# Drain of the software pipeline: softmax of the last tile shared between Scalar and Vector engines, and the closing work of the last three tiles reordered

A Trainium2 kernel in raw Bass, reviewed for correctness before it was run.

## The reference

~~~python
import numpy as np
import jax
import jax.numpy as jnp
def _softmax(x, axis=-1):
    return jax.nn.softmax(x, axis=axis)
def _gelu(x):
    return jax.nn.gelu(x, approximate=True)
def _silu(x):
    return jax.nn.silu(x)
def _sigmoid(x):
    return jax.nn.sigmoid(x)
def _layernorm(x, axis=-1, eps=1e-05):
    m = jnp.mean(x, axis=axis, keepdims=True)
    v = jnp.var(x, axis=axis, keepdims=True)
    return (x - m) / jnp.sqrt(v + eps)
def _scatter_add(tgt, idx, src, axis=0):
    return tgt.at[idx].add(src)
def _segment_sum(src, seg, n):
    return jax.ops.segment_sum(src, seg, n)
kernel_name = 'mk_xattn_ffn_d1_seqx_r8_f614dd'
def setup_inputs(seed: int=0):
    np.random.seed(seed)
    _w = jnp.asarray
    def _rec_inputs():
        import jax
        import jax.numpy as jnp
        _rk = jax.random.key(seed)
        x = -0.0003929 + 0.9999 * jax.random.normal(jax.random.fold_in(_rk, 1), (16, 64, 512), jnp.float32)
        _lenS = 64 - jax.random.randint(jax.random.fold_in(_rk, 7), (16,), 0, max(1, 64 // 4) + 1, jnp.int32)
        _lenS2 = 64 - jax.random.randint(jax.random.fold_in(_rk, 8), (16,), 0, max(1, 64 // 4) + 1, jnp.int32)
        _ctx_4096P = jax.random.normal(jax.random.fold_in(_rk, 11), (16, 16, 512), jnp.float32)
        _ctx_4096c = jax.random.dirichlet(jax.random.fold_in(_rk, 511), 0.3 * jnp.ones((16,), jnp.float32), (16, 64))
        _ctx_4096t = jnp.einsum('bsk,bkd->bsd', _ctx_4096c, _ctx_4096P)
        _ctx_4096t = _ctx_4096t * jax.lax.rsqrt(jnp.mean(jnp.square(_ctx_4096t)) + 1e-12) * 0.953939
        ctx_4096 = 2.81802e-05 + 1.00001 * (_ctx_4096t + 0.3 * jax.random.normal(jax.random.fold_in(_rk, 611), (16, 64, 512), jnp.float32))
        itok_BxS2_0_2047 = jax.random.randint(jax.random.fold_in(_rk, 12), (16, 64), 0, 256, jnp.int32)
        return (x, ctx_4096, itok_BxS2_0_2047)
    x, ctx_4096, itok_BxS2_0_2047 = _rec_inputs()
    def _L0_xattn_setup():
        import jax, jax.numpy as jnp
        import numpy as np
        HIDDEN = 512
        N_HEADS = 32
        N_KV_HEADS = 8
        HEAD_DIM = HIDDEN // N_HEADS
        N_REP = N_HEADS // N_KV_HEADS
        ROPE_THETA = 10000.0
        B, S = (2, 256)
        def _rotate_half(x):
            x1, x2 = jnp.split(x, 2, axis=-1)
            return jnp.concatenate((-x2, x1), axis=-1)
        def _rope_cos_sin(position_ids):
            inv_freq = 1.0 / ROPE_THETA ** (jnp.arange(0, HEAD_DIM, 2, dtype=jnp.float32) / HEAD_DIM)
            freqs = position_ids[..., None].astype(jnp.float32) * inv_freq
            emb = jnp.concatenate((freqs, freqs), axis=-1)
            return (jnp.cos(emb)[:, None, :, :], jnp.sin(emb)[:, None, :, :])
        key = jax.random.key(seed)
        ks = jax.random.split(key, 9)
        sc = 1.0 / np.sqrt(HIDDEN)
        query = jax.random.normal(ks[0], (B, S, HIDDEN), jnp.float32)
        key_t = jax.random.normal(ks[1], (B, S, HIDDEN), jnp.float32)
        value = jax.random.normal(ks[2], (B, S, HIDDEN), jnp.float32)
        position_ids = jnp.sort(jax.random.randint(ks[3], (B, S), 0, S), axis=-1)
        Wq = jax.random.normal(ks[4], (HIDDEN, N_HEADS * HEAD_DIM), jnp.float32) * sc
        Wk = jax.random.normal(ks[5], (HIDDEN, N_KV_HEADS * HEAD_DIM), jnp.float32) * sc
        Wv = jax.random.normal(ks[6], (HIDDEN, N_KV_HEADS * HEAD_DIM), jnp.float32) * sc
        Wo = jax.random.normal(ks[7], (N_HEADS * HEAD_DIM, HIDDEN), jnp.float32) * sc
        return {'query': query, 'key': key_t, 'value': value, 'position_ids': position_ids, 'Wq': Wq, 'Wk': Wk, 'Wv': Wv, 'Wo': Wo}
    _L0_xattn_all = _L0_xattn_setup()
    _L0_xattn_in = {k: v for k, v in _L0_xattn_all.items() if k in ('Wq', 'Wk', 'Wv', 'Wo')}
    del _L0_xattn_all
    def _L0_ffn_setup():
        import jax, jax.numpy as jnp
        import numpy as np
        IN_F = 512
        OUT_F = 512
        RANK = 8
        NUM_EXPERTS = 64
        TOP_K = 16
        ROUTER_DIM = 16
        ALPHA = 32
        SCALING = ALPHA / TOP_K
        BOTTLENECK = NUM_EXPERTS * RANK
        key = jax.random.key(seed)
        ks = jax.random.split(key, 5)
        x = jax.random.normal(ks[0], (4, 512, IN_F), dtype=jnp.float32)
        bound_a = float(np.sqrt(6.0 / IN_F))
        A_w = jax.random.uniform(ks[1], (BOTTLENECK, IN_F), jnp.float32, -bound_a, bound_a)
        B_w = jax.random.normal(ks[2], (OUT_F, BOTTLENECK), dtype=jnp.float32) * 0.02
        Wq_w = jax.random.normal(ks[3], (ROUTER_DIM, IN_F), dtype=jnp.float32) * 0.02
        keys = jax.random.normal(ks[4], (NUM_EXPERTS, ROUTER_DIM), dtype=jnp.float32) * 0.01
        return {'x': x, 'A_w': A_w, 'B_w': B_w, 'Wq_w': Wq_w, 'keys': keys}
    _L0_ffn_all = _L0_ffn_setup()
    _L0_ffn_in = {k: v for k, v in _L0_ffn_all.items() if k in ('A_w', 'B_w', 'Wq_w', 'keys')}
    del _L0_ffn_all
    return {'x': x, 'ctx_4096': ctx_4096, 'itok_BxS2_0_2047': itok_BxS2_0_2047, 'L0_xattn_Wq': _L0_xattn_in['Wq'], 'L0_xattn_Wk': _L0_xattn_in['Wk'], 'L0_xattn_Wv': _L0_xattn_in['Wv'], 'L0_xattn_Wo': _L0_xattn_in['Wo'], 'L0_ffn_A_w': _L0_ffn_in['A_w'], 'L0_ffn_B_w': _L0_ffn_in['B_w'], 'L0_ffn_Wq_w': _L0_ffn_in['Wq_w'], 'L0_ffn_keys': _L0_ffn_in['keys']}
def reference(x, ctx_4096, itok_BxS2_0_2047, L0_xattn_Wq, L0_xattn_Wk, L0_xattn_Wv, L0_xattn_Wo, L0_ffn_A_w, L0_ffn_B_w, L0_ffn_Wq_w, L0_ffn_keys):
    import jax
    import jax.numpy as jnp
    def _L0_xattn_ref(query, key, value, position_ids, Wq, Wk, Wv, Wo):
        import jax, jax.numpy as jnp
        import numpy as np
        HIDDEN = 512
        N_HEADS = 32
        N_KV_HEADS = 8
        HEAD_DIM = HIDDEN // N_HEADS
        N_REP = N_HEADS // N_KV_HEADS
        ROPE_THETA = 10000.0
        B, S = (2, 256)
        def _rotate_half(x):
            x1, x2 = jnp.split(x, 2, axis=-1)
            return jnp.concatenate((-x2, x1), axis=-1)
        def _rope_cos_sin(position_ids):
            inv_freq = 1.0 / ROPE_THETA ** (jnp.arange(0, HEAD_DIM, 2, dtype=jnp.float32) / HEAD_DIM)
            freqs = position_ids[..., None].astype(jnp.float32) * inv_freq
            emb = jnp.concatenate((freqs, freqs), axis=-1)
            return (jnp.cos(emb)[:, None, :, :], jnp.sin(emb)[:, None, :, :])
        nb, q_len, _ = query.shape
        q = jnp.einsum('bse,ef->bsf', query, Wq).reshape(nb, q_len, N_HEADS, HEAD_DIM).transpose(0, 2, 1, 3)
        k = jnp.einsum('bse,ef->bsf', key, Wk).reshape(nb, q_len, N_KV_HEADS, HEAD_DIM).transpose(0, 2, 1, 3)
        v = jnp.einsum('bse,ef->bsf', value, Wv).reshape(nb, q_len, N_KV_HEADS, HEAD_DIM).transpose(0, 2, 1, 3)
        cos, sin = _rope_cos_sin(position_ids)
        q = q * cos + _rotate_half(q) * sin
        k = k * cos + _rotate_half(k) * sin
        k = jnp.repeat(k, N_REP, axis=1)
        v = jnp.repeat(v, N_REP, axis=1)
        scale = 1.0 / jnp.sqrt(jnp.asarray(HEAD_DIM, q.dtype))
        scores = jnp.einsum('bhqd,bhkd->bhqk', q, k) * scale
        probs = jax.nn.softmax(scores, axis=-1)
        ctx = jnp.einsum('bhqk,bhkd->bhqd', probs, v)
        ctx = ctx.transpose(0, 2, 1, 3).reshape(nb, q_len, N_HEADS * HEAD_DIM)
        return jnp.einsum('bsf,fe->bse', ctx, Wo)
    def _L0_ffn_ref(x, A_w, B_w, Wq_w, keys):
        import jax, jax.numpy as jnp
        import numpy as np
        IN_F = 512
        OUT_F = 512
        RANK = 8
        NUM_EXPERTS = 64
        TOP_K = 16
        ROUTER_DIM = 16
        ALPHA = 32
        SCALING = ALPHA / TOP_K
        BOTTLENECK = NUM_EXPERTS * RANK
        q = jnp.einsum('bsd,rd->bsr', x, Wq_w)
        scores = jnp.einsum('bsr,er->bse', q, keys)
        top_vals, top_idx = jax.lax.top_k(scores, TOP_K)
        top_w = jax.nn.softmax(top_vals, axis=-1)
        gate = jnp.sum(jax.nn.one_hot(top_idx, NUM_EXPERTS, dtype=top_w.dtype) * top_w[..., None], axis=-2)
        z = jnp.einsum('bsd,nd->bsn', x, A_w)
        z = z.reshape(*z.shape[:-1], NUM_EXPERTS, RANK)
        z_gated = (z * gate[..., None]).reshape(*z.shape[:-2], BOTTLENECK)
        out = jnp.einsum('bsn,on->bso', z_gated, B_w) * SCALING
        return out
    x = x + _L0_xattn_ref(_layernorm(x, axis=-1), ctx_4096, ctx_4096, itok_BxS2_0_2047, L0_xattn_Wq, L0_xattn_Wk, L0_xattn_Wv, L0_xattn_Wo)
    x = x + _L0_ffn_ref(_layernorm(x, axis=-1), L0_ffn_A_w, L0_ffn_B_w, L0_ffn_Wq_w, L0_ffn_keys)
    return x
_drawn_inputs = setup_inputs
def setup_inputs(seed=0):
    import zlib
    import numpy as np
    out = dict(_drawn_inputs(seed))
    spreads = {}
    factors = {}
    for name, (base, spread) in spreads.items():
        noise = np.random.default_rng([zlib.crc32(name.encode()), seed]).standard_normal(out[name].shape)
        drawn = base * np.exp(spread * noise) if base else spread * noise
        out[name] = jnp.asarray(drawn.astype(out[name].dtype))
    for name, factor in factors.items():
        out[name] = (out[name] * factor).astype(out[name].dtype)
    return out
~~~

## The kernel before

This version passed the check below.

Parts that the change does not touch are left out, as marked.

~~~python
import numpy as np
import concourse.bass as bass
from concourse import mybir
from contextlib import ExitStack
F32 = mybir.dt.float32
F32R = mybir.dt.float32r
I32 = mybir.dt.int32
ALU = mybir.AluOpType
ACT = mybir.ActivationFunctionType
AX = mybir.AxisListType
P = 128
BATCH = 64
D = 512
DK = D // P
HD = 16
KVH = 8
REP = 4
PAIRS = KVH // 2
KV = KVH * HD
E = 64
RANK = 8
TOP = 16
ROUTER = 16
AM = E + D
HALF = AM // 2
E0 = (HALF - E) // RANK
TOKENS = 1024
T = TOKENS // P
U = 4
EPS = 1e-5
SCALE = float(HD) ** -0.5
GATE_SCALE = 32 / TOP
STEPS = 12
WARM = 10
TAKEN = -3.0e38
MAGIC = 1.5 * 2.0 ** 23
TWO_PI = 2 * np.pi
PI_A = float(np.round(TWO_PI * 2 ** 8) / 2 ** 8)
PI_B = float(np.round((TWO_PI - PI_A) * 2 ** 20) / 2 ** 20)
PI_C = float(np.float32(TWO_PI - PI_A - PI_B))
PI_LOW = float(np.nextafter(np.float32(np.pi), np.float32(0)))
# ... lines 42 to 47 left out
def build(nc, x, xT, cT, pos, wq, wkv, wo, aT, router, bT, out):
    ctx = ExitStack()
    with ctx:
        def sb(name, shape, dt=F32):
            return ctx.enter_context(nc.sbuf_tensor(name, shape, dt))
        def pb(name, shape):
            return ctx.enter_context(nc.psum_tensor(name, shape, F32))
        def sem(name):
            return ctx.enter_context(nc.semaphore(name))
# ... lines 57 to 68 left out
        am_hi, am_lo = sb("am_hi", [P, DK, AM], F32R), sb("am_lo", [P, DK, AM], F32R)
        b_hi, b_lo = sb("b_hi", [P, DK, D], F32R), sb("b_lo", [P, DK, D], F32R)
        b_sb = wq_sb
        warm = sb("warm", [P, D], mybir.dt.bfloat16)
# ... lines 73 to 92 left out
        kT_hi, kT_lo = sb("kT_hi", [P, P], F32R), sb("kT_lo", [P, P], F32R)
        qT_hi, qT_lo = sb("qT_hi", [P, 2, REP, BATCH], F32R), sb("qT_lo", [P, 2, REP, BATCH], F32R)
        k_bd_hi = sb("k_bd_hi", [P, 2, KVH, BATCH], F32R)
        k_bd_lo = sb("k_bd_lo", [P, 2, KVH, BATCH], F32R)
        v_bd = sb("v_bd", [P, 2, PAIRS, 2 * HD])
        neg_top = sb("neg_top", [P, U, KVH])
        e_un = sb("e_un", [P, 2, D])
        sums = sb("sums", [P, U, KVH])
        inv = sb("inv", [P, U, KVH])
        prob = sb("prob", [P, 2, D])
        pT = sb("pT", [P, 2, PAIRS, REP * BATCH])
        oT_hi = sb("oT_hi", [P, REP, 2, BATCH], F32R)
        oT_lo = sb("oT_lo", [P, REP, 2, BATCH], F32R)
        bn2, mv2, ve2, rstd2 = sb("bn2", [P, 6]), sb("mv2", [P, 2]), sb("ve2", [P, 1]), sb("rstd2", [P, 1])
        x2, x2_last = sb("x2", [P, D]), sb("x2_last", [P, D])
        x2T_hi, x2T_lo = sb("x2T_hi", [P, DK, P], F32R), sb("x2T_lo", [P, DK, P], F32R)
        s_sb, s_a, s_b = sb("s_sb", [P, E]), sb("s_a", [P, E]), sb("s_b", [P, E])
        top_a, top_b = sb("top_a", [P, 8]), sb("top_b", [P, 8])
        neg_max, e_sum, e_inv, g_scale = (sb(n, [P, 1]) for n in ("neg_max", "e_sum", "e_inv", "g_scale"))
        e_sb, e_top, gate = sb("e_sb", [P, E]), sb("e_top", [P, E]), sb("gate", [P, E])
        zg = sb("zg", [P, D])
        zT_hi, zT_lo = sb("zT_hi", [P, DK, P], F32R), sb("zT_lo", [P, DK, P], F32R)
        res = sb("res", [P, D])
        ps_s = pb("ps_s", [P, 2, D])
        ps_d = pb("ps_d", [P, D])
        ps_o = pb("ps_o", [P, 2, REP * BATCH])
        ps_w0, ps_w1 = pb("ps_w0", [P, D]), pb("ps_w1", [P, D])
        ps_t0, ps_t1 = pb("ps_t0", [P, D]), pb("ps_t1", [P, D])
        MEAN_A, MEAN_B = ps_w1[:, 0:HALF], ps_d[:, 0:HALF]
        ROUTE = ps_o[:].rearrange("p b n -> p (b n)")[:, 0:DK * E]
        def is_last(t):
            return isinstance(t, int) and t == T - 1
        def x2_of(t):
            return x2_last if is_last(t) else x2
        def y_bank(t):
            return ps_s[:, 0, :] if is_last(t) else ps_w1[:]
        def z_bank(t, half):
            if is_last(t):
                return (ps_d[:], ps_o[:].rearrange("p b n -> p (b n)"))[half]
            return (ps_w1[:], ps_w0[:])[half]
        def out_bank(t):
            return ps_w1[:] if is_last(t) else ps_w0[:]
        ld = {n: sem("ld_" + n) for n in ("c", "x", "xnat0", "xnat", "pos", "wkv", "wo", "am",
                                           "router", "b")}
        ld_wq = [sem(f"ld_wq{k}") for k in range(DK)]
        warm_ok = sem("warm_ok")
# ... lines 139 to 158 left out
        k_rot = sem("k_rot")
        v_st_ok = sem("v_st_ok")
        q_rot = sem("q_rot")
        q_r_ok = sem("q_r_ok")
        kT_ps, qT_ps = sem("kT_ps"), sem("qT_ps")
        kT_hi_ok, kT_lo_ok = sem("kT_hi_ok"), sem("kT_lo_ok")
        qT_hi_ok, qT_lo_ok = sem("qT_hi_ok"), sem("qT_lo_ok")
        k_bd_ok = sem("k_bd_ok")
        v_bd_ok = sem("v_bd_ok")
        s_ps = sem("s_ps")
        max_ok = sem("max_ok")
        exp_ok = sem("exp_ok")
        inv_ok = sem("inv_ok")
        prob_ok = sem("prob_ok")
        pT_ps = sem("pT_ps")
        pT_ok = sem("pT_ok")
        o_ps = sem("o_ps")
        oT_hi_ok, oT_lo_ok = sem("oT_hi_ok"), sem("oT_lo_ok")
        y_ps = sem("y_ps")
        x2_ok = sem("x2_ok")
        stat2 = sem("stat2")
        rstd2_ok = sem("rstd2_ok")
        x2T_ps, x2T_hi_ok, x2T_lo_ok = sem("x2T_ps"), sem("x2T_hi_ok"), sem("x2T_lo_ok")
        z_ps = sem("z_ps")
        s_ok = sem("s_ok")
        top_step = sem("top_step")
        e_ok = sem("e_ok")
        zg_ok = sem("zg_ok")
        zT_ps, zT_hi_ok, zT_lo_ok = sem("zT_ps"), sem("zT_hi_ok"), sem("zT_lo_ok")
        out_ps = sem("out_ps")
        res_ok = sem("res_ok")
        stored = sem("stored")
        block = ctx.enter_context(nc.Block())
        def pipeline(eng, step, finish):
            def tiles(i):
                return [t if t >= 0 else None for t in (i + 1, i, i - 1, i - 2)]
            for i in (-1, 0, 1, 2):
                step(*tiles(i))
# ... lines 197 to 200 left out
        def _(sp):
# ... lines 202 to 218 left out
            def store_tile(t):
                sp.wait_ge(res_ok, t + 1)
                sp.dma_start(out[t], res[:]).then_inc(stored, 16)
            load_tile(1)
            sp.wait_ge(wq_h, DK)
# ... lines 224 to 235 left out
        def _(pool):
# ... lines 237 to 257 left out
            def normalise(a, u):
# ... lines 259 to 261 left out
                pool.tensor_tensor(prob[:, u % 2, :].rearrange("p (h k) -> p h k", h=KVH),
                                   e_un[:, u % 2, :].rearrange("p (h k) -> p h k", h=KVH),
                                   inv[:, u, :].unsqueeze(2).broadcast_to([P, KVH, BATCH]),
                                   ALU.mult).then_inc(prob_ok, 1)
            def c_low(p):
                pool.wait_ge(c_hi_ok, nth(1, p, 1))
# ... lines 268 to 280 left out
            def deviation2(f):
                pool.wait_ge(stat2, nth(3, f, 3))
                if later(f):
                    pool.wait_ge(top_step, nth(STEPS, f, 0))
# ... lines 285 to 342 left out
        def _(act):
# ... lines 344 to 354 left out
            for c in range(2):
                act.activation(cs[:, :, 8 * c:8 * c + 8], abs_r[:], ACT.Sin, scale=-1.0,
                               bias=half_pi[:]).then_inc(cs_ok, 1)
            def exps(a, u, heads=range(KVH)):
                act.wait_ge(max_ok, nth(U, a, u + 1))
                if later(a) or u >= 2:
                    act.wait_ge(prob_ok, nth(U, a, u - 1))
                for h in heads:
                    c = slice(BATCH * h, BATCH * (h + 1))
                    last = act.activation(e_un[:, u % 2, c], ps_s[:, u % 2, c], ACT.Exp,
                                          bias=neg_top[:, u, h:h + 1], accum_out=sums[:, u, h:h + 1])
                if h == KVH - 1:
                    last.then_inc(exp_ok, 1)
            def turned(a, u):
                act.wait_ge(pT_ps, nth(U, a, u + 1))
                b, rp = u // 2, u % 2
                if later(a):
                    act.wait_ge(o_ps, nth(2, a, b - 1))
                act.activation(pT[:, b, :, P * rp:P * (rp + 1)],
                               ps_d[:].rearrange("p (g q) -> p g q", g=PAIRS), ACT.Copy).then_inc(pT_ok, 1)
            def o_high(a, b):
                act.wait_ge(o_ps, nth(2, a, b + 1))
                if later(a):
                    act.wait_ge(y_ps, nth(1, a, 0))
                act.activation(oT_hi[:, :, b, :], ps_o[:, b, :].rearrange("p (r q) -> p r q", r=REP),
                               ACT.Copy).then_inc(oT_hi_ok, 1)
# ... lines 381 to 386 left out
            def x_high(p):
# ... lines 388 to 391 left out
                act.activation(xT_hi[:], xT_in[:], ACT.Copy).then_inc(x_hi_ok, 1)
            def value_blocks(a):
                act.wait_ge(v_st_ok, nth(1, a, 1))
                if later(a):
                    act.wait_ge(o_ps, nth(2, a, 0))
                else:
                    act.wait_ge(mask_step, 3)
                for b in range(2):
                    for h in range(2):
                        act.activation(
                            v_bd[BATCH * h:BATCH * (h + 1), b, :, HD * h:HD * (h + 1)],
                            v_st[BATCH * b:BATCH * (b + 1), :]
                            .rearrange("p (g h d) -> p g h d", g=PAIRS, h=2)[:, :, h, :],
                            ACT.Copy).then_inc(v_bd_ok, 1)
# ... lines 406 to 416 left out
            def q_high(p):
# ... lines 418 to 420 left out
                act.activation(qT_hi[:].rearrange("p b r q -> p r b q"),
                               ps_t0[:].rearrange("p (r b q) -> p r b q", r=REP, b=2),
                               ACT.Copy).then_inc(qT_hi_ok, 1)
            def x2_high(f):
                act.wait_ge(x2T_ps, nth(1, f, 1))
                if later(f):
# ... lines 427 to 434 left out
            def expert_exps(f):
                act.wait_ge(s_ok, nth(1, f, 1))
                act.wait_ge(rstd2_ok, nth(1, f, 1))
                act.wait_ge(top_step, nth(STEPS, f, 3))
                act.activation(e_sb[:], s_sb[:], ACT.Exp, scale=rstd2[:], bias=neg_max[:]).then_inc(e_ok, 1)
            def z_high(g):
                act.wait_ge(zT_ps, nth(1, g, 1))
                act.activation(zT_hi[:], ps_t1[:].rearrange("p (k q) -> p k q", k=DK), ACT.Copy)\
                   .then_inc(zT_hi_ok, 1)
            def step(p, a, f, g):
                if first(p):
# ... lines 446 to 458 left out
                    q_high(p)
                    return
                c_high(p)
                if first(a):
                    x_high(p)
                if f is not None:
                    o_high(f, 1)
                if g is not None:
                    z_high(g)
                exps(a, 0)
                value_blocks(a)
                values_out(p)
                exps(a, 1)
                k_high(p)
                turned(a, 0)
                if later(a):
                    x_high(p)
                exps(a, 2)
                turned(a, 1)
                exps(a, 3, range(KVH // 2))
                if f is not None:
                    x2_high(f)
                exps(a, 3, range(KVH // 2, KVH))
                if first(a):
                    q_high(p)
                turned(a, 2)
                o_high(a, 0)
                if f is not None:
                    expert_scores(f)
                turned(a, 3)
                if later(a):
                    q_high(p)
                if f is not None:
                    expert_exps(f)
            def finish(p, a, f, g):
                exps(a, 0)
                z_high(g)
                o_high(f, 1)
                exps(a, 1)
                turned(a, 0)
                value_blocks(a)
                exps(a, 2)
                turned(a, 1)
                exps(a, 3)
                turned(a, 2)
                o_high(a, 0)
                turned(a, 3)
                o_high(a, 1)
                x2_high(f)
                expert_scores(f)
                expert_exps(f)
                x2_high(a)
                expert_scores(a)
                z_high(f)
                expert_exps(a)
                z_high(a)
            pipeline(act, step, finish)
        @block.vector
        def _(dve):
            dve.memset(warm[:], 0.0).then_inc(warm_ok, 1)
            dve.wait_ge(ld["pos"], 16)
# ... lines 520 to 522 left out
            J = HD // 2
            dve.tensor_tensor(ang[:], pos_f[:].unsqueeze(2).broadcast_to([P, T, J]),
                              freq[:].unsqueeze(1).broadcast_to([P, T, J]), ALU.mult).then_inc(rope_step, 1)
            dve.wait_ge(rope_step, 2)
            dve.tensor_scalar(turns[:], ang[:], float(1 / TWO_PI), MAGIC, ALU.mult, ALU.add).then_inc(rope_step, 1)
            dve.wait_ge(rope_step, 3)
            dve.tensor_scalar(turns[:], turns[:], MAGIC, None, ALU.subtract).then_inc(rope_step, 1)
            dve.wait_ge(rope_step, 4)
            for n, (part, src) in enumerate(((PI_A, ang[:]), (PI_B, rem[:, 0]), (PI_C, rem[:, 1]))):
                dve.scalar_tensor_tensor(rem[:, n], turns[:], -part, src, ALU.mult, ALU.add)\
                   .then_inc(rope_step, 1)
                dve.wait_ge(rope_step, 5 + n)
# ... lines 535 to 549 left out
            def am_centre(cols, mean, n):
                dve.wait_ge(mean_am, n)
                for k in range(DK):
                    dve.tensor_tensor(am_sb[:, k, cols], am_sb[:, k, cols], mean, ALU.subtract)\
                       .then_inc(am_cent, 1)
            def top(a, u):
                dve.wait_ge(s_ps, nth(U, a, u + 1))
                dve.tensor_reduce(neg_top[:, u, :], ps_s[:, u % 2, :].rearrange("p (h k) -> p h k", h=KVH),
                                  AX.X, ALU.max, negate=True).then_inc(max_ok, 1)
            def invert(a, u):
                dve.wait_ge(exp_ok, nth(U, a, u + 1))
                dve.reciprocal(inv[:, u, :], sums[:, u, :]).then_inc(inv_ok, 1)
            def o_low(a, b):
                dve.wait_ge(oT_hi_ok, nth(2, a, b + 1))
                dve.tensor_tensor(oT_lo[:, :, b, :], ps_o[:, b, :].rearrange("p (r q) -> p r q", r=REP),
                                  oT_hi[:, :, b, :].bitcast(F32), ALU.subtract).then_inc(oT_lo_ok, 1)
            def table(t, at, n):
                return t[:, at:at + HD].rearrange("p (s j) -> p s j", s=2).unsqueeze(1)\
                    .broadcast_to([P, n, 2, J])
            def rotate_k(p):
                dve.wait_ge(kv_ps, nth(1, p, 1))
                k_ps = ps_w1[:, 0:KV].rearrange("p (h s j) -> p h s j", h=KVH, s=2)
                dve.tensor_tensor(k_a[:].rearrange("p (h s j) -> p h s j", h=KVH, s=2), k_ps,
                                  table(cs[:, p, :], 0, KVH), ALU.mult).then_inc(k_rot, 1)
                dve.tensor_tensor(k_b[:].rearrange("p (h s j) -> p h s j", h=KVH, s=2), k_ps[:, :, ::-1, :],
                                  table(cs[:, p, :], HD, KVH), ALU.mult).then_inc(k_rot, 1)
                dve.wait_ge(k_rot, nth(3, p, 2))
                if later(p):
                    dve.wait_ge(kT_ps, nth(1, p, 0))
                dve.tensor_tensor(k_r[:], k_a[:], k_b[:], ALU.add).then_inc(k_rot, 1)
            def k_low(p):
                dve.wait_ge(kT_hi_ok, nth(1, p, 1))
# ... lines 582 to 585 left out
            def statistics1(p):
                dve.wait_ge(ld["xnat0" if first(p) else "xnat"], 16)
                dve.bn_stats(bn1[:], x_sb[:, p, :]).then_inc(stat1, 1)
            def variance1(p):
                dve.bn_aggr(mv1[:], bn1[:]).then_inc(stat1, 1)
# ... lines 591 to 599 left out
            def rotate_q(p):
# ... lines 601 to 604 left out
                H = REP * KVH
# ... lines 606 to 613 left out
                dve.tensor_tensor(q_r[:].rearrange("p (r k d) -> p k r d", r=REP, k=KVH),
                                  q_a[:].rearrange("p (k r d) -> p k r d", r=REP, k=KVH),
                                  q_b[:].rearrange("p (k r d) -> p k r d", r=REP, k=KVH),
                                  ALU.add).then_inc(q_r_ok, 1)
            def q_low(p):
                dve.wait_ge(qT_hi_ok, nth(1, p, 1))
                dve.tensor_tensor(qT_lo[:].rearrange("p b r q -> p r b q"),
                                  ps_t0[:].rearrange("p (r b q) -> p r b q", r=REP, b=2),
                                  qT_hi[:].bitcast(F32).rearrange("p b r q -> p r b q"),
                                  ALU.subtract).then_inc(qT_lo_ok, 1)
            def residual(f):
                dve.wait_ge(y_ps, nth(1, f, 1))
                if later(f) and not is_last(f):
                    dve.wait_ge(x2T_ps, nth(1, f, 0))
                    dve.wait_ge(res_ok, nth(1, f, 0))
                dve.tensor_tensor(x2_of(f)[:], y_bank(f), x_sb[:, f, :], ALU.add).then_inc(x2_ok, 1)
            def statistics2(f):
                dve.wait_ge(x2_ok, nth(1, f, 1))
                dve.bn_stats(bn2[:], x2_of(f)[:]).then_inc(stat2, 1)
                dve.wait_ge(stat2, nth(3, f, 1))
            def variance2(f):
                dve.bn_aggr(mv2[:], bn2[:]).then_inc(stat2, 1)
                dve.wait_ge(stat2, nth(3, f, 2))
                if later(f):
                    dve.wait_ge(rstd2_ok, nth(1, f, 0))
                dve.tensor_scalar_add(ve2[:], mv2[:, 1:2], EPS).then_inc(stat2, 1)
            def x2_low(f):
                dve.wait_ge(x2T_hi_ok, nth(1, f, 1))
                dve.tensor_tensor(x2T_lo[:], ps_t0[:].rearrange("p (k q) -> p k q", k=DK),
                                  x2T_hi[:].bitcast(F32), ALU.subtract).then_inc(x2T_lo_ok, 1)
            def route(f, meanwhile):
                dve.wait_ge(s_ok, nth(1, f, 1))
                dve.memset(e_top[:, 0:1], 0.0).then_inc(top_step, 1)
# ... lines 647 to 669 left out
                dve.tensor_scalar_mul(gate[:], e_top[:], g_scale[:]).then_inc(top_step, 1)
            def gated(f):
                dve.wait_ge(top_step, nth(STEPS, f, 12))
                if later(f):
                    dve.wait_ge(zT_ps, nth(1, f, 0))
                n0 = E0 * RANK
                dve.tensor_tensor(zg[:, 0:n0].rearrange("p (e r) -> p e r", r=RANK),
                                  z_bank(f, 0)[:, E:HALF].rearrange("p (e r) -> p e r", r=RANK),
                                  gate[:, 0:E0].unsqueeze(2).broadcast_to([P, E0, RANK]),
                                  ALU.mult).then_inc(zg_ok, 1)
                dve.wait_ge(z_ps, nth(2, f, 2))
                dve.tensor_tensor(zg[:, n0:D].rearrange("p (e r) -> p e r", r=RANK),
                                  z_bank(f, 1)[:, 0:HALF].rearrange("p (e r) -> p e r", r=RANK),
                                  gate[:, E0:E].unsqueeze(2).broadcast_to([P, E - E0, RANK]),
                                  ALU.mult).then_inc(zg_ok, 1)
            def z_low(g):
                dve.wait_ge(zT_hi_ok, nth(1, g, 1))
                dve.tensor_tensor(zT_lo[:], ps_t1[:].rearrange("p (k q) -> p k q", k=DK),
                                  zT_hi[:].bitcast(F32), ALU.subtract).then_inc(zT_lo_ok, 1)
            def result(g):
                dve.wait_ge(out_ps, nth(1, g, 1))
                if later(g):
                    dve.wait_ge(stored, nth(16, g, 0))
                dve.tensor_tensor(res[:], out_bank(g), x2_of(g)[:], ALU.add).then_inc(res_ok, 1)
            def step(p, a, f, g):
                if first(p):
                    dve.wait_ge(mean_q, 1)
                    for k in range(DK):
                        dve.tensor_tensor(wq_sb[:, k, :], wq_sb[:, k, :], ps_w0[:], ALU.subtract)\
                           .then_inc(wq_cent, 1)
                    dve.wait_ge(cs_ok, 4)
                    rotate_k(p)
                    for k in range(1, DK):
                        split_lo(wq_lo, wq_sb, wq_hi, wq_h, wq_l, k)
                    statistics1(p)
                    dve.wait_ge(stat1, 1)
# ... lines 706 to 708 left out
                    rotate_q(p)
                    am_centre(slice(0, HALF), MEAN_A, 1)
                    q_low(p)
                    return
                top(a, 0)
                top(a, 1)
                if first(a):
                    am_centre(slice(HALF, AM), MEAN_B, 2)
                if g is not None:
                    z_low(g)
                if f is not None:
                    o_low(f, 1)
                rotate_k(p)
                invert(a, 0)
                statistics1(p)
                if g is not None:
                    result(g)
                if first(f):
                    dve.wait_ge(ld["b"], 16)
                    for k in range(DK):
                        split_hi(b_sb, b_hi, b_h, k)
                dve.wait_ge(stat1, nth(3, p, 1))
                top(a, 2)
                variance1(p)
                invert(a, 1)
                k_low(p)
                if first(a):
                    top(a, 3)
                    q_table(p)
                    rotate_q(p)
                    invert(a, 2)
                    dve.wait_ge(am_cent, 2 * DK)
                    split_am(0)
                    split_am(1)
                    q_low(p)
                    invert(a, 3)
                    split_am(2)
                    o_low(a, 0)
                    split_am(3)
                    return
                if first(f):
                    split_lo(b_lo, b_sb, b_hi, b_h, b_l2, 2)
                residual(f)
                top(a, 3)
                invert(a, 2)
                statistics2(f)
                q_table(p)
                variance2(f)
                if first(f):
                    split_lo(b_lo, b_sb, b_hi, b_h, b_l2, 3)
                x2_low(f)
                invert(a, 3)
                rotate_q(p)
                o_low(a, 0)
                route(f, lambda: q_low(p))
                gated(f)
            def finish(p, a, f, g):
                top(a, 0)
                top(a, 1)
                invert(a, 0)
                z_low(g)
                o_low(f, 1)
                top(a, 2)
                invert(a, 1)
                top(a, 3)
                result(g)
                invert(a, 2)
                invert(a, 3)
                o_low(a, 0)
                residual(f)
                o_low(a, 1)
                statistics2(f)
                variance2(f)
                x2_low(f)
                residual(a)
                statistics2(a)
                variance2(a)
                route(f, lambda: None)
                x2_low(a)
                gated(f)
                route(a, lambda: z_low(f))
                gated(a)
                result(f)
                z_low(a)
                result(a)
            pipeline(dve, step, finish)
        @block.tensor
        def _(pe):
            def product(dst, hi, lo, w_hi, w_lo, cols, chunks=range(DK)):
                for k in chunks:
                    pe.matmul(dst, hi(k), w_hi[:, k, cols], start=(k == 0), stop=False)
                    pe.matmul(dst, hi(k), w_lo[:, k, cols], start=False, stop=False)
                    mm = pe.matmul(dst, lo(k), w_hi[:, k, cols], start=False, stop=(k == DK - 1))
                return mm
            def chunk(t):
                return lambda k: t[:, k, :]
            def turn(dst, src, n):
                for k in range(n):
                    mm = pe.transpose(dst[:, P * k:P * (k + 1)], src[:, P * k:P * (k + 1)], ident[:])
                return mm
            pe.wait_ge(warm_ok, 1)
            for _ in range(WARM):
                pe.matmul(ps_t0[:], warm[:, 0:P], warm[:], start=True, stop=True)
            def scores(a, u):
                b, rp = u // 2, u % 2
                if u == 0:
# ... lines 815 to 817 left out
                if later(a) or u >= 2:
                    pe.wait_ge(exp_ok, nth(U, a, u - 1))
                dst = ps_s[:, u % 2, :]
                q_hi, q_lo = (q[:, b, 2 * rp:2 * rp + 2, :].rearrange("p r q -> p (r q)") for q in (qT_hi, qT_lo))
                k_hi, k_lo = (k[:, b].rearrange("p h k -> p (h k)") for k in (k_bd_hi, k_bd_lo))
                pe.matmul(dst, q_hi, k_hi, start=True, stop=False)
                pe.matmul(dst, q_hi, k_lo, start=False, stop=False)
                pe.matmul(dst, q_lo, k_hi, start=False, stop=True).then_inc(s_ps, 1)
            def turn_unit(a, u):
                pe.wait_ge(prob_ok, nth(U, a, u + 1))
                if later(a) or u >= 1:
                    pe.wait_ge(pT_ok, nth(U, a, u))
                else:
                    pe.wait_ge(am_cent, 2 * DK)
                turn(ps_d, prob[:, u % 2, :], PAIRS).then_inc(pT_ps, 1)
            def values(a, b):
                pe.wait_ge(pT_ok, nth(U, a, 2 * b + 2))
                pe.wait_ge(v_bd_ok, nth(4, a, 4))
# ... lines 836 to 839 left out
                for c in range(PAIRS):
                    mm = pe.matmul(ps_o[32 * c:32 * c + 32, b, :], v_bd[:, b, c, :], pT[:, b, c, :],
                                   start=True, stop=True)
                mm.then_inc(o_ps, 1)
            def project_kv(p):
                pe.wait_ge(c_hi_ok, nth(1, p, 1))
# ... lines 846 to 848 left out
            def turn_k(p):
                pe.wait_ge(k_rot, nth(3, p, 3))
                pe.transpose(ps_t1[:, 0:P], k_r[:], ident[:]).then_inc(kT_ps, 1)
            def project_q(chunks):
                return product(ps_w0[:], chunk(xT_hi), chunk(xT_lo), wq_hi, wq_lo, slice(0, D), chunks)
            def turn_q(p):
                pe.wait_ge(q_r_ok, nth(1, p, 1))
                turn(ps_t0, q_r, REP).then_inc(qT_ps, 1)
            def mean_down(dst, cols):
                for k in range(DK):
                    mm = pe.matmul(dst, mean_w[:], am_sb[:, k, cols], start=(k == 0), stop=(k == DK - 1))
                mm.then_inc(mean_am, 1)
            def project_out(f):
                if first(f):
                    pe.wait_ge(wo_h, REP)
                    pe.wait_ge(wo_l, REP)
                pe.wait_ge(oT_hi_ok, nth(2, f, 2))
                pe.wait_ge(oT_lo_ok, nth(2, f, 2))
                product(y_bank(f), *(lambda k, o=o: o[:, k].rearrange("p b q -> p (b q)") for o in (oT_hi, oT_lo)),
                        wo_hi, wo_lo, slice(0, D)).then_inc(y_ps, 1)
            def turn_x2(f):
                pe.wait_ge(x2_ok, nth(1, f, 1))
                turn(ps_t0, x2_of(f), DK).then_inc(x2T_ps, 1)
            def project_down(f, half):
                if half == 0:
                    if first(f):
                        pe.wait_ge(am_h, DK)
                        pe.wait_ge(am_l, DK)
                    pe.wait_ge(x2T_hi_ok, nth(1, f, 1))
                    pe.wait_ge(x2T_lo_ok, nth(1, f, 1))
                product(z_bank(f, half)[:, 0:HALF], chunk(x2T_hi), chunk(x2T_lo), am_hi, am_lo,
                        slice(HALF * half, HALF * (half + 1))).then_inc(z_ps, 1)
            def turn_zg(g):
                pe.wait_ge(zg_ok, nth(2, g, 2))
                turn(ps_t1, zg, DK).then_inc(zT_ps, 1)
            def project_up(g):
                if first(g):
                    pe.wait_ge(b_l, 2)
                    pe.wait_ge(b_l2, 2)
                pe.wait_ge(zT_hi_ok, nth(1, g, 1))
                pe.wait_ge(zT_lo_ok, nth(1, g, 1))
                product(out_bank(g), chunk(zT_hi), chunk(zT_lo), b_hi, b_lo, slice(0, D)).then_inc(out_ps, 1)
            def start_up():
                pe.wait_ge(const_ok, 1)
                for k in range(DK):
                    pe.wait_ge(ld_wq[k], 16)
                    mm = pe.matmul(ps_w0[:], mean_w[:], wq_sb[:, k, :], start=(k == 0), stop=(k == DK - 1))
                mm.then_inc(mean_q, 1)
                pe.wait_ge(ld["router"], 16)
                for k in range(DK):
                    mm = pe.matmul(ROUTE[:, E * k:E * (k + 1)], router_sb[:, P * k:P * (k + 1)],
                                   router_sb[:, D:D + E], start=True, stop=True)
                mm.then_inc(route_w, 1)
                pe.wait_ge(wkv_l, 1)
                project_kv(0)
# ... lines 904 to 909 left out
                for k in range(1, DK):
                    pe.wait_ge(wq_l, k)
                    mm = project_q([k])
                mm.then_inc(q_ps, 1)
                pe.wait_ge(ld["am"], 16)
                pe.wait_ge(route_w, 2)
                pe.wait_ge(v_st_ok, 1)
                mean_down(MEAN_A, slice(0, HALF))
                turn_q(0)
                mean_down(MEAN_B, slice(HALF, AM))
            def step(p, a, f, g):
                if first(p):
                    start_up()
                    return
                scores(a, 0)
                scores(a, 1)
                if g is not None:
                    pe.wait_ge(kT_lo_ok, nth(1, p, 0))
                    turn_zg(g)
# ... lines 929 to 938 left out
                else:
                    pe.wait_ge(zg_ok, nth(2, g, 1))
                    project_kv(p)
                    project_up(g)
# ... lines 943 to 947 left out
                turn_k(p)
                turn_unit(a, 0)
                if f is not None:
                    pe.wait_ge(v_st_ok, nth(1, p, 1))
                    project_out(f)
                scores(a, 3)
                turn_unit(a, 1)
                if first(a):
                    turn_q(p)
                else:
                    pe.wait_ge(x_hi_ok, nth(1, p, 1))
                    pe.wait_ge(x_lo_ok, nth(1, p, 1))
                    if g is not None:
                        pe.wait_ge(res_ok, nth(1, g, 1))
                    else:
                        pe.wait_ge(q_rot, nth(2, p, 0))
                    project_q(range(DK // 2))
                    pe.wait_ge(qT_lo_ok, nth(1, p, 0))
                    turn_x2(f)
                    project_q(range(DK // 2, DK)).then_inc(q_ps, 1)
                turn_unit(a, 2)
                values(a, 0)
                if f is not None:
                    project_down(f, 0)
                turn_unit(a, 3)
                if f is not None:
                    pe.wait_ge(x2T_lo_ok, nth(1, f, 1))
                    turn_q(p)
                    pe.wait_ge(q_rot, nth(2, p, 2))
                    project_down(f, 1)
                values(a, 1)
            def finish(p, a, f, g):
                scores(a, 0)
                scores(a, 1)
                pe.wait_ge(kT_lo_ok, T)
                turn_zg(g)
                scores(a, 2)
                turn_unit(a, 0)
                scores(a, 3)
                turn_unit(a, 1)
                project_up(g)
                turn_unit(a, 2)
                values(a, 0)
                turn_unit(a, 3)
                pe.wait_ge(zg_ok, nth(2, g, 1))
                project_out(f)
                values(a, 1)
                pe.wait_ge(qT_lo_ok, T)
                turn_x2(f)
                pe.wait_ge(exp_ok, U * T)
                project_out(a)
                project_down(f, 0)
                pe.wait_ge(res_ok, nth(1, g, 1))
                project_down(f, 1)
                turn_x2(a)
                project_down(a, 0)
                turn_zg(f)
                project_down(a, 1)
                project_up(f)
                turn_zg(a)
                project_up(a)
            pipeline(pe, step, finish)
def kernel(x, ctx_4096, itok_BxS2_0_2047, L0_xattn_Wq, L0_xattn_Wk, L0_xattn_Wv, L0_xattn_Wo,
           L0_ffn_A_w, L0_ffn_B_w, L0_ffn_Wq_w, L0_ffn_keys):
    import concourse.bacc as bacc
    from concourse.bass_utils import run_bass_kernel_spmd
    def rows(w):
        return w.reshape(DK, P, -1).transpose(1, 0, 2)
    def turned(a):
        return a.reshape(T, P, DK, P).transpose(0, 3, 2, 1)
    x, c = np.asarray(x), np.asarray(ctx_4096)
    wo = np.asarray(L0_xattn_Wo).reshape(KVH, REP, HD, D).transpose(0, 2, 1, 3).reshape(KV, REP, D)
# ... lines 1020 to 1033 left out
    ins = [nc.dram_tensor(n, a.shape, mybir.dt.from_np(a.dtype), kind="ExternalInput").ap()
           for n, a in arrays.items()]
    out = nc.dram_tensor("out", (T, P, D), F32, kind="ExternalOutput").ap()
# ... lines 1037 to 1040 left out
~~~

## The change

The change shortens the tail of the kernel, where tiles 7, 6 and 5 are finished without new work arriving. For units 1 and 3 of the last tile, the Vector engine adds the negated maximum and sums the exponentials, so the Scalar engine issues one wide Exp in place of eight per-head ones. Tile 6 gets its own residual buffer beside tile 7's. The Tensor, Vector and Scalar engine orders in `finish` are rearranged, with `project_up(g)` split in two, so that attention of the last tile overlaps the feed-forward work of the tiles before it.

~~~diff
--- before.py
+++ after.py
@@ -103,9 +103,10 @@
         pT = sb("pT", [P, 2, PAIRS, REP * BATCH])
         oT_hi = sb("oT_hi", [P, REP, 2, BATCH], F32R)
         oT_lo = sb("oT_lo", [P, REP, 2, BATCH], F32R)
         bn2, mv2, ve2, rstd2 = sb("bn2", [P, 6]), sb("mv2", [P, 2]), sb("ve2", [P, 1]), sb("rstd2", [P, 1])
-        x2, x2_last = sb("x2", [P, D]), sb("x2_last", [P, D])
+        x2 = sb("x2", [P, D])
+        x2_end = sb("x2_end", [P, 2, D])
         x2T_hi, x2T_lo = sb("x2T_hi", [P, DK, P], F32R), sb("x2T_lo", [P, DK, P], F32R)
         s_sb, s_a, s_b = sb("s_sb", [P, E]), sb("s_a", [P, E]), sb("s_b", [P, E])
         top_a, top_b = sb("top_a", [P, 8]), sb("top_b", [P, 8])
         neg_max, e_sum, e_inv, g_scale = (sb(n, [P, 1]) for n in ("neg_max", "e_sum", "e_inv", "g_scale"))
@@ -122,9 +123,9 @@
         ROUTE = ps_o[:].rearrange("p b n -> p (b n)")[:, 0:DK * E]
         def is_last(t):
             return isinstance(t, int) and t == T - 1
         def x2_of(t):
-            return x2_last if is_last(t) else x2
+            return x2_end[:, t - (T - 2), :] if isinstance(t, int) and t >= T - 2 else x2[:]
         def y_bank(t):
             return ps_s[:, 0, :] if is_last(t) else ps_w1[:]
         def z_bank(t, half):
             if is_last(t):
@@ -167,8 +168,10 @@
         v_bd_ok = sem("v_bd_ok")
         s_ps = sem("s_ps")
         max_ok = sem("max_ok")
         exp_ok = sem("exp_ok")
+        diff_ok = sem("diff_ok")
+        sum_ok = sem("sum_ok")
         inv_ok = sem("inv_ok")
         prob_ok = sem("prob_ok")
         pT_ps = sem("pT_ps")
         pT_ok = sem("pT_ok")
@@ -364,8 +367,11 @@
                     last = act.activation(e_un[:, u % 2, c], ps_s[:, u % 2, c], ACT.Exp,
                                           bias=neg_top[:, u, h:h + 1], accum_out=sums[:, u, h:h + 1])
                 if h == KVH - 1:
                     last.then_inc(exp_ok, 1)
+            def exps_shifted(a, u, n):
+                act.wait_ge(diff_ok, n)
+                act.activation(e_un[:, u % 2, :], e_un[:, u % 2, :], ACT.Exp).then_inc(exp_ok, 1)
             def turned(a, u):
                 act.wait_ge(pT_ps, nth(U, a, u + 1))
                 b, rp = u // 2, u % 2
                 if later(a):
@@ -491,21 +497,21 @@
                 if f is not None:
                     expert_exps(f)
             def finish(p, a, f, g):
                 exps(a, 0)
+                exps_shifted(a, 1, 1)
                 z_high(g)
                 o_high(f, 1)
-                exps(a, 1)
                 turned(a, 0)
-                value_blocks(a)
                 exps(a, 2)
                 turned(a, 1)
-                exps(a, 3)
+                exps_shifted(a, 3, 2)
+                value_blocks(a)
                 turned(a, 2)
                 o_high(a, 0)
+                x2_high(f)
                 turned(a, 3)
                 o_high(a, 1)
-                x2_high(f)
                 expert_scores(f)
                 expert_exps(f)
                 x2_high(a)
                 expert_scores(a)
@@ -558,8 +564,20 @@
                                   AX.X, ALU.max, negate=True).then_inc(max_ok, 1)
             def invert(a, u):
                 dve.wait_ge(exp_ok, nth(U, a, u + 1))
                 dve.reciprocal(inv[:, u, :], sums[:, u, :]).then_inc(inv_ok, 1)
+            def shift(a, u):
+                dve.wait_ge(max_ok, nth(U, a, u + 1))
+                dve.wait_ge(prob_ok, nth(U, a, u - 1))
+                dve.tensor_tensor(e_un[:, u % 2, :].rearrange("p (h k) -> p h k", h=KVH),
+                                  ps_s[:, u % 2, :].rearrange("p (h k) -> p h k", h=KVH),
+                                  neg_top[:, u, :].unsqueeze(2).broadcast_to([P, KVH, BATCH]),
+                                  ALU.add).then_inc(diff_ok, 1)
+            def sum_up(a, u, n):
+                dve.wait_ge(exp_ok, nth(U, a, u + 1))
+                dve.reduce_sum(sums[:, u, :], e_un[:, u % 2, :].rearrange("p (h k) -> p h k", h=KVH),
+                               AX.X).then_inc(sum_ok, 1)
+                dve.wait_ge(sum_ok, n)
             def o_low(a, b):
                 dve.wait_ge(oT_hi_ok, nth(2, a, b + 1))
                 dve.tensor_tensor(oT_lo[:, :, b, :], ps_o[:, b, :].rearrange("p (r q) -> p r q", r=REP),
                                   oT_hi[:, :, b, :].bitcast(F32), ALU.subtract).then_inc(oT_lo_ok, 1)
@@ -622,15 +640,15 @@
                                   qT_hi[:].bitcast(F32).rearrange("p b r q -> p r b q"),
                                   ALU.subtract).then_inc(qT_lo_ok, 1)
             def residual(f):
                 dve.wait_ge(y_ps, nth(1, f, 1))
-                if later(f) and not is_last(f):
+                if later(f) and not (isinstance(f, int) and f >= T - 2):
                     dve.wait_ge(x2T_ps, nth(1, f, 0))
                     dve.wait_ge(res_ok, nth(1, f, 0))
-                dve.tensor_tensor(x2_of(f)[:], y_bank(f), x_sb[:, f, :], ALU.add).then_inc(x2_ok, 1)
+                dve.tensor_tensor(x2_of(f), y_bank(f), x_sb[:, f, :], ALU.add).then_inc(x2_ok, 1)
             def statistics2(f):
                 dve.wait_ge(x2_ok, nth(1, f, 1))
-                dve.bn_stats(bn2[:], x2_of(f)[:]).then_inc(stat2, 1)
+                dve.bn_stats(bn2[:], x2_of(f)).then_inc(stat2, 1)
                 dve.wait_ge(stat2, nth(3, f, 1))
             def variance2(f):
                 dve.bn_aggr(mv2[:], bn2[:]).then_inc(stat2, 1)
                 dve.wait_ge(stat2, nth(3, f, 2))
@@ -689,9 +707,9 @@
             def result(g):
                 dve.wait_ge(out_ps, nth(1, g, 1))
                 if later(g):
                     dve.wait_ge(stored, nth(16, g, 0))
-                dve.tensor_tensor(res[:], out_bank(g), x2_of(g)[:], ALU.add).then_inc(res_ok, 1)
+                dve.tensor_tensor(res[:], out_bank(g), x2_of(g), ALU.add).then_inc(res_ok, 1)
             def step(p, a, f, g):
                 if first(p):
                     dve.wait_ge(mean_q, 1)
                     for k in range(DK):
@@ -764,29 +782,33 @@
                 gated(f)
             def finish(p, a, f, g):
                 top(a, 0)
                 top(a, 1)
+                shift(a, 1)
                 invert(a, 0)
+                sum_up(a, 1, 1)
+                invert(a, 1)
                 z_low(g)
                 o_low(f, 1)
                 top(a, 2)
-                invert(a, 1)
                 top(a, 3)
-                result(g)
+                shift(a, 3)
                 invert(a, 2)
+                residual(f)
+                sum_up(a, 3, 2)
                 invert(a, 3)
                 o_low(a, 0)
-                residual(f)
-                o_low(a, 1)
                 statistics2(f)
                 variance2(f)
                 x2_low(f)
+                o_low(a, 1)
+                route(f, lambda: None)
                 residual(a)
+                gated(f)
                 statistics2(a)
+                result(g)
                 variance2(a)
-                route(f, lambda: None)
                 x2_low(a)
-                gated(f)
                 route(a, lambda: z_low(f))
                 gated(a)
                 result(f)
                 z_low(a)
@@ -880,15 +902,17 @@
                         slice(HALF * half, HALF * (half + 1))).then_inc(z_ps, 1)
             def turn_zg(g):
                 pe.wait_ge(zg_ok, nth(2, g, 2))
                 turn(ps_t1, zg, DK).then_inc(zT_ps, 1)
-            def project_up(g):
+            def project_up(g, chunks=range(DK)):
                 if first(g):
                     pe.wait_ge(b_l, 2)
                     pe.wait_ge(b_l2, 2)
                 pe.wait_ge(zT_hi_ok, nth(1, g, 1))
                 pe.wait_ge(zT_lo_ok, nth(1, g, 1))
-                product(out_bank(g), chunk(zT_hi), chunk(zT_lo), b_hi, b_lo, slice(0, D)).then_inc(out_ps, 1)
+                mm = product(out_bank(g), chunk(zT_hi), chunk(zT_lo), b_hi, b_lo, slice(0, D), chunks)
+                if DK - 1 in chunks:
+                    mm.then_inc(out_ps, 1)
             def start_up():
                 pe.wait_ge(const_ok, 1)
                 for k in range(DK):
                     pe.wait_ge(ld_wq[k], 16)
@@ -981,26 +1005,27 @@
                 scores(a, 1)
                 pe.wait_ge(kT_lo_ok, T)
                 turn_zg(g)
                 scores(a, 2)
+                scores(a, 3)
                 turn_unit(a, 0)
-                scores(a, 3)
                 turn_unit(a, 1)
-                project_up(g)
+                pe.wait_ge(zg_ok, nth(2, g, 1))
+                project_out(f)
                 turn_unit(a, 2)
                 values(a, 0)
-                turn_unit(a, 3)
-                pe.wait_ge(zg_ok, nth(2, g, 1))
-                project_out(f)
-                values(a, 1)
                 pe.wait_ge(qT_lo_ok, T)
                 turn_x2(f)
+                turn_unit(a, 3)
+                project_up(g, range(DK // 2))
+                values(a, 1)
+                project_down(f, 0)
                 pe.wait_ge(exp_ok, U * T)
                 project_out(a)
-                project_down(f, 0)
+                project_up(g, range(DK // 2, DK))
+                turn_x2(a)
                 pe.wait_ge(res_ok, nth(1, g, 1))
                 project_down(f, 1)
-                turn_x2(a)
                 project_down(a, 0)
                 turn_zg(f)
                 project_down(a, 1)
                 project_up(f)
~~~

## The check

The check is the build for the chip, then a run in the instruction-level simulator with its race detector on. The run must end, and the outputs must be finite and agree with the reference within bounds. The ways it can end:

A. it passes
B. a data race: two accesses to the same memory (SBUF, PSUM or DRAM) that nothing orders, a PSUM bank conflict among them
C. a semaphore race: a wait that different increments can meet, or an increment or clear that is not ordered with a wait and can change what the wait sees
D. deadlock or hang: instructions wait on each other for ever, whether the build finds the cycle, the simulator stops, or the run times out
E. NaN or inf turns up in an output or on the way
F. wrong values: finite, but they differ from the reference by more than the check allows
G. a read of memory that was never written or still holds another tile's data, or an access out of bounds
H. the build refuses the kernel: no space, an operand or instruction that the hardware rules do not allow, or a check of the builder such as low-precision accumulation
I. the chip stops the program with an error

## The review, before the run

In `finish`, the waits and `kT_lo_ok, T` fix the tiles at a = 7, f = 6, g = 5. `nth(n, t, k)` reads as n·t + k, which agrees with `sp.wait_ge(res_ok, t + 1)`.

**Shifted exponentials: safe.**
- `shift(a, 1)` waits for `max_ok` 30 and `prob_ok` 28, so `neg_top` is written and `e_un` slot 1 is free.
- `shift(a, 3)` waits for `prob_ok` 30, so `normalise(a, 1)` has finished reading slot 1.
- `diff_ok` reaches 1 and then 2, matching `exps_shifted(a, 1, 1)` and `exps_shifted(a, 3, 2)`.
- `scores(a, 3)` overwrites `ps_s[:, 1]` after `exp_ok` 30. That follows `diff_ok` 1, and so follows the Vector read of the bank.
- `sum_up` waits on its own `sum_ok` before `invert` reads `sums`.
- The old Exp had no scale, so adding `neg_top` first gives the same value. The add takes one PSUM input, which is allowed.

**Buffers: safe.**
- `x2_end` separates tiles 6 and 7, while tile 5 stays in `x2`. Dropping the `x2T_ps` and `res_ok` waits in `residual(6)` is therefore sound.
- The extra space is 2 KiB per partition.

**PSUM banks: safe as far as the code shows.**
- `ps_w1`: `project_out(6)` follows `zg_ok` 11. `project_down(6, 0)` follows `x2T_lo_ok` 7, after `residual(6)` has read the bank.
- `ps_t0`: `turn_x2(7)` comes after the `x2T_lo_ok` wait inside `project_down(6, 0)`.
- `ps_s[:, 0]`: `project_out(7)` follows `exp_ok` 32.
- `ps_w0`: the split `project_up(5)` keeps one accumulation group open, and nothing else writes that bank in between. `out_ps` is incremented only with the last chunk.
- `ps_o`: `values` has omitted waits, unchanged by this diff. They must order it against `o_low`.

**Progress up to `project_out(7)`: no cycle found.** `residual(6)` needs `project_out(6)`, which needs only `o_low(6, 1)` and earlier work. `x2_high(6)` ahead of `turned(7, 3)` needs only `turn_x2(6)`. `route(6)` needs `z_ps` 13 through `expert_scores`, and `project_down(6, 0)` supplies it.

**Least trusted place: `result(g)` moved behind `gated(f)` on the Vector engine.**

The Vector order is now `route(f)`, `residual(a)`, `gated(f)`, `statistics2(a)`, `result(g)`. The second half of `gated(6)` begins with `dve.wait_ge(z_ps, nth(2, f, 2))`, which needs 14. Tiles 0 to 5 contribute 12 increments and `project_down(6, 0)` makes 13. Only `project_down(6, 1)` brings 14.

The Tensor order is `project_up(g, range(DK // 2, DK))`, `turn_x2(a)`, `pe.wait_ge(res_ok, nth(1, g, 1))`, `project_down(f, 1)`. That wait needs `res_ok` 6. The steps ran `result` for tiles 0 to 4, leaving 5. The sixth increment belongs to `result(5)`, which stands behind `gated(6)` in the Vector stream.

The Vector engine therefore waits at `z_ps` 14 for the Tensor engine, while the Tensor engine waits at `res_ok` 6 for the Vector engine. Both streams are in order and no other instruction raises either semaphore.

The wait itself protects a real hazard: `out_bank(5)` and `z_bank(6, 1)` are both `ps_w0`. The old order ran `result(g)` well before `gated(f)`, so the cycle did not exist. `turn_x2(7)` still gets through, because `residual(7)` stands ahead of `gated(6)`.

The Scalar and Pool engines then starve, and the stores of tiles 5, 6 and 7 never start. No earlier race, bad operand or uninitialised read turned up on the way to this point.

Chances: A 2%, B 4%, C 1%, D 90%, E 0.5%, F 0.5%, G 0.5%, H 1%, I 0.5%.

Forecast: D

## The result

The version deadlocked.

~~~text
DeadlockException: Deadlock detected!
simulate(): machine quiescent with 32 timeline(s) still parked — deadlock:
  core 0 I-1458: parked on SemWait { wait: SyncWait { sync_type: semaphore, id: 176, ant_name: Some("z_ps"), wait_mode: sem_ge_imm, wait_value: Some(14), wait_reg: None }, receive_overhead_ns: 7 }
  core 0 I-1460: parked on DeviceAcquire { device: Engine { engine: DVE, component: WAIT_STAGE }, role: OTHER, parts: DeviceParts { mask: 65535, mode: 0 } }
  core 0 I-1463: parked on DeviceAcquire { device: Engine { engine: DVE, component: WAIT_STAGE }, role: OTHER, parts: DeviceParts { mask: 65535, mode: 0 } }
  core 0 I-2344: parked on DeviceAcquire { device: Engine { engine: PE, component: WAIT_STAGE }, role: OTHER, parts: DeviceParts { mask: 65535, mode: 0 } }
  core 0 I-2344: parked on SemWait { wait: SyncWait { sync_type: semaphore, id: 185, ant_name: Some("res_ok"), wait_mode: sem_ge_imm, wait_value: Some(6), wait_reg: None }, receive_overhead_ns: 29 }
  core 0 I-2345: parked on DeviceAcquire { device: Engine { engine: PE, component: WAIT_STAGE }, role: OTHER, parts: DeviceParts { mask: 65535, mode: 0 } }
  core 0 I-2346: parked on DeviceAcquire { device: Engine { engine: PE, component: WAIT_STAGE }, role: OTHER, parts: DeviceParts { mask: 65535, mode: 0 } }
  core 0 I-2347: parked on DeviceAcquire { device: Engine { engine: PE, component: WAIT_STAGE }, role: OTHER, parts: DeviceParts { mask: 65535, mode: 0 } }
  core 0 I-2348: parked on DeviceAcquire { device: Engine { engine: PE, component: WAIT_STAGE }, role: OTHER, parts: DeviceParts { mask: 65535, mode: 0 } }
  core 0 I-2349: parked on DeviceAcquire { device: Engine { engine: PE, component: WAIT_STAGE }, role: OTHER, parts: DeviceParts { mask: 65535, mode: 0 } }
  core 0 I-2350: parked on DeviceAcquire { device: Engine { engine: PE, component: WAIT_STAGE }, role: OTHER, parts: DeviceParts { mask: 65535, mode: 0 } }
  core 0 I-2351: parked on DeviceAcquire { device: Engine { engine: PE, component: WAIT_STAGE }, role: OTHER, parts: DeviceParts { mask: 65535, mode: 0 } }
  core 0 I-2440: parked on SemWait { wait: SyncWait { sync_type: semaphore, id: 185, ant_name: Some("res_ok"), wait_mode: sem_ge_reg, wait_value: Non
~~~

## The repair

A later version passed the same check. Against the failing version:

~~~diff
--- before.py
+++ after.py
@@ -797,21 +797,21 @@
                 sum_up(a, 3, 2)
                 invert(a, 3)
                 o_low(a, 0)
                 statistics2(f)
                 variance2(f)
                 x2_low(f)
                 o_low(a, 1)
                 route(f, lambda: None)
                 residual(a)
+                result(g)
+                statistics2(a)
                 gated(f)
-                statistics2(a)
-                result(g)
                 variance2(a)
                 x2_low(a)
                 route(a, lambda: z_low(f))
                 gated(a)
                 result(f)
                 z_low(a)
                 result(a)
             pipeline(dve, step, finish)
         @block.tensor
~~~

## Why

The fault is the order of two calls in the Vector engine's `finish`, set against one wait in the Tensor engine's `finish`.

The failing Vector stream reads, in code order, `route(f, lambda: None)`, `residual(a)`, `gated(f)`, `statistics2(a)`, `result(g)`. Inside `gated`, between its two multiplies, stands `dve.wait_ge(z_ps, nth(2, f, 2))`. The waiter is thus ahead of `result(g)`, which ends in `.then_inc(res_ok, 1)`.

The Tensor stream reads, in code order, `project_up(g, range(DK // 2, DK))`, `turn_x2(a)`, `pe.wait_ge(res_ok, nth(1, g, 1))`, `project_down(f, 1)`. Here the `res_ok` waiter is ahead of the call that ends in `.then_inc(z_ps, 1)`.

With eight tiles, `finish` handles a = 7, f = 6 and g = 5.
- `z_ps`: tiles 0 to 5 give two increments each, 12 in all. `project_down(6, 0)` makes 13, and only `project_down(6, 1)` makes 14.
- `res_ok`: tiles 0 to 4 give 5, and only `result(5)` makes 6.

The Vector engine stops at `z_ps` 14, which lies behind the Tensor engine's `res_ok` wait. The Tensor engine stops at `res_ok` 6, which lies behind the Vector engine's `z_ps` wait. Each stream is in order, so neither holder is reached. The tool shows both values: I-1458 is parked on `z_ps` with `wait_value: Some(14)`, and I-2344 on `res_ok` with `wait_value: Some(6)`. Apart from a second line for I-2344 itself, the DVE and PE lines parked on `WAIT_STAGE` fit instructions queued behind those two.

The old order had no such cycle. There `result(g)` came after `top(a, 3)`, long before `gated(f)`.

The repair moves `result(g)` to directly after `residual(a)` and before `gated(f)`. `result(5)` needs `out_ps` 6, from the second half of `project_up(g)`, which the Tensor stream issues before its `res_ok` wait. That half follows `project_out(a)`, whose `oT_lo_ok` wait is met by `o_low(a, 1)`, earlier in the Vector stream. `turn_x2(a)` needs `x2_ok` from `residual(a)`, which is also earlier. So `res_ok` reaches 6, `project_down(f, 1)` runs, and `gated(f)` gets `z_ps` 14.

This is a cure. The `res_ok` wait stays, and it guards a real reuse: `out_bank(5)` and `z_bank(6, 1)` are both `ps_w0`, so tile 6 must not overwrite the bank before `result(5)` has read it. Deleting the wait in the failing order would have traded the hang for wrong values: `project_down(6, 1)` would overwrite columns of the bank, and `result(5)`, behind the `z_ps` 14 wait in `gated(6)`, would read them as tile 5's output (by the code, not run).

The repair also puts `statistics2(a)` ahead of `gated(f)`. It waits on `x2_ok` and on its own `stat2`, and it raises neither semaphore of the cycle, so by the code it has nothing to do with the deadlock. Moving `result(g)` alone was not run.

The shared softmax, the `x2_end` buffer, the split `project_up` and the Scalar order are unchanged between the failing and the passing version, so none of them needed correction for this check. The message is cut off at I-2440, a further `res_ok` waiter with a register-held value. It fits the store loop's `sp.wait_ge(res_ok, t + 1)`, but its engine and value are not shown.

## On a chip

Yes: both waits are real semaphore waits in in-order engine streams, so the program would never finish on a chip. The Trainium skill's page "Debugging Trainium Hangs" names an unsatisfiable set of semaphore waits as a cause of kernel hangs; the cycle itself rests on the code, and no chip run is shown.

## The review in hindsight

The review forecast D and named the cycle that the tool reported, with both values, `z_ps` 14 and `res_ok` 6.

The deciding step was to write out the Vector order and the Tensor order side by side and count the increments that each had made: "Tiles 0 to 5 contribute 12 increments and `project_down(6, 0)` makes 13", and "The sixth increment belongs to `result(5)`, which stands behind `gated(6)` in the Vector stream."

It also checked what the wait was for, and found that `out_bank(5)` and `z_bank(6, 1)` share `ps_w0`. That showed the order of the calls to be at fault and the wait to be needed. The passing version agrees: it keeps the wait and moves `result(g)`.

The parts that the review called safe stayed unchanged in the version that passed.

## What to carry to other kernels

When calls are reordered within one engine's stream, list for each moved call the semaphores it raises and find every engine's wait on them, its own included. Then check that no wait now ahead of the moved call depends on work behind one of those waits. Count the increments with real tile numbers, since a helper such as `gated` can hide a wait between its two instructions. If a wait guards the reuse of a bank, keep the wait and look for an earlier place for the call that raises its semaphore, checking that place in the same way.
